# A change to a kernel

A Trainium2 kernel in raw Bass. Each change is traced through the code before it is run; then its result is given, and at the end why.

## The inputs

From the reference program:

~~~python
kernel_name = 'mk_xattn_ffn_d4_seqx_r4_7f59fb'
~~~

The reference program's inputs, by name, type and shape:

~~~text
x: float32 [4, 512, 512]
ctx_1024: float32 [4, 512, 256]
fside_BxSx2_0: float32 [4, 512, 2]
L0_xattn_in_proj_w: float32 [512, 256]
L0_xattn_conv_w: float32 [512, 4]
L0_xattn_conv_b: float32 [512]
L0_xattn_x_proj_w: float32 [48, 512]
L0_xattn_dt_proj_w: float32 [512, 16]
L0_xattn_dt_proj_b: float32 [512]
L0_xattn_A_log: float32 [512, 16]
L0_xattn_D: float32 [512]
L0_ffn_gate_W_packed: int32 [4096, 256]
L0_ffn_gate_scales: float32 [4096, 16]
L0_ffn_up_W_packed: int32 [4096, 256]
L0_ffn_up_scales: float32 [4096, 16]
L0_ffn_down_W_packed: int32 [512, 2048]
L0_ffn_down_scales: float32 [512, 128]
L1_xattn_Wq: float32 [512, 512]
L1_xattn_Wkv: float32 [256, 1024]
L1_xattn_Wout: float32 [512, 512]
L1_xattn_bout: float32 [512]
L1_ffn_w_gate: float32 [2048, 512]
L1_ffn_w_up: float32 [2048, 512]
L1_ffn_w_down: float32 [512, 2048]
L2_xattn_Wq: float32 [128, 256]
L2_xattn_bq: float32 [128]
L2_xattn_Wk: float32 [128, 256]
L2_xattn_bk: float32 [128]
L2_ffn_w1: float32 [2048, 512]
L2_ffn_g1: float32 [512]
L2_ffn_w2: float32 [2048, 512]
L2_ffn_g2: float32 [512]
L2_ffn_w3: float32 [512, 2048]
L2_ffn_g3: float32 [2048]
L3_xattn_in_proj_w: float32 [512, 256]
L3_xattn_conv_w: float32 [512, 1, 4]
L3_xattn_conv_b: float32 [512]
L3_xattn_x_proj_w: float32 [48, 512]
L3_xattn_dt_proj_w: float32 [512, 16]
L3_xattn_dt_proj_b: float32 [512]
L3_xattn_A_log: float32 [512, 16]
L3_xattn_D: float32 [512]
L3_ffn_W_gate: float32 [16, 512]
L3_ffn_W_qkv: float32 [1536, 512]
~~~

## The kernel

This version passes the check below. Parts that the changes do not touch are left out, as marked.

~~~python
from contextlib import ExitStack
import numpy as np
import concourse.bass as bass
from concourse import mybir
F32 = mybir.dt.float32
BF16 = mybir.dt.bfloat16
F16 = mybir.dt.float16
F32R = mybir.dt.float32r
I32 = mybir.dt.int32
ALU = mybir.AluOpType
ACT = mybir.ActivationFunctionType
AX = mybir.AxisListType
P = 128
B, L, D = 4, 512, 512
C = 256
NT = B * L // P
TB = L // P
KD = D // P
KC = C // P
BANK = 512
MAGIC = 1.5 * 2.0 ** 23
class Chain:
    def __init__(self, eng, sem):
        self.eng, self.sem, self.n, self.base = eng, sem, 0, 0
    def did(self, ins):
        ins.then_inc(self.sem, 1)
        self.n += 1
        return self.base + self.n
    def settle(self):
        self.eng.wait_ge(self.sem, self.base + self.n)
    def step(self, ins):
        self.did(ins)
        self.settle()
class Chip:
    def __init__(self, nc, ctx):
        self.nc, self.ctx, self.count = nc, ctx, 0
        self.X = self.sb("X", [P, NT, D])
        self.XN = self.sb("XN", [P, NT, D])
        self.ctxT = self.sb("ctxT", [P, KC, B * L])
        self.ident = self.sb("ident", [P, P])
        self.identb = self.sb("identb", [P, P], BF16)
        self.absmean = self.sb("absmean", [P, 6])
        self.loaded, self.stored = nc.alloc_semaphore("x_loaded"), nc.alloc_semaphore("output_stored")
        self.stores = 0
    def sb(self, name, shape, dt=F32, ctx=None):
        return (ctx or self.ctx).enter_context(self.nc.sbuf_tensor(name, shape, dt))
    def ps(self, name, shape, dt=F32, ctx=None):
        return (ctx or self.ctx).enter_context(self.nc.psum_tensor(name, shape, dt))
    def sem(self, name):
        return self.nc.alloc_semaphore(name)
    def run(self, stage, *args, **kw):
        with self.nc.cleanup_on_exit():
            stage(self, *args, **kw)
        self.nc.all_engine_barrier()
class ScanWeights:
    def __init__(self, chip, name, st, in_w, conv_w, conv_b, x_w, dt_w, dt_b, a_log, d_skip, rows=None, spare=None):
        self.EB, self.R, self.N, self.TAPS = in_w.shape[0] // P, dt_w.shape[1], a_log.shape[1], conv_w.shape[1]
        self.W = self.R + 2 * self.N
        self.in_w, self.x_w, self.dt_w, self.a_log = in_w, x_w, dt_w, a_log
        self.conv_w, self.vectors = conv_w, (conv_b, dt_b, d_skip)
        def sb(n, shape):
            return chip.sb(f"{name}_{n}", shape, F32, st)
        if rows:
# ... lines 64 to 70 stand in the diff
        self.a_in = sb("a_in", [P, self.EB, self.N])
        self.small = sb("small", [P, self.EB, self.TAPS + 3])
        self.s_rows, self.s_small = chip.sem(name + "_rows_loaded"), chip.sem(name + "_small_loaded")
    ROWS, SMALL = 48, 80
    def load_rows(self, sp):
        sp.dma_start(self.in_rows[:], self.in_w.rearrange("(e p) c -> p e c", p=P)).then_inc(self.s_rows, 16)
        sp.dma_start(self.x_rows[:], self.x_w).then_inc(self.s_rows, 16)
        sp.dma_start(self.dt_rows[:], self.dt_w.rearrange("(e p) c -> p e c", p=P)).then_inc(self.s_rows, 16)
    def load_small(self, sp):
        small, taps = self.small, self.TAPS
        sp.dma_start(self.a_in[:], self.a_log.rearrange("(e p) c -> p e c", p=P)).then_inc(self.s_small, 16)
        sp.dma_start(small[:, :, 0:taps], self.conv_w.rearrange("(e p) c -> p e c", p=P)).then_inc(self.s_small, 16)
        for i, v in enumerate(self.vectors):
# ... lines 84 to 97 stand in the diff
                     ).then_inc(self.s_half, 16)
def stage_start(chip, x, ctx_dram, weights, pos, freq, table):
    nc = chip.nc
    X, ctxT, ident = chip.X, chip.ctxT, chip.ident
    with ExitStack() as st:
        cn = chip.sb("ctx_rows", [P, NT, C], F32, st)
        pt = chip.ps("ctx_pt", [P, 2, 4, P], F32, st)
        A = pos.shape[2]
# ... lines 106 to 117 left out
        s_c = chip.sem("start_ctx")
        s_one, s_id, s_idb = chip.sem("start_zero"), chip.sem("start_ident"), chip.sem("start_identb")
# ... lines 120 to 122 left out
        def _(sp):
# ... lines 124 to 128 left out
            sp.dma_start(cn[:], ctx_dram.rearrange("b (t p) c -> p (b t) c", p=P)).then_inc(s_c, 16)
# ... lines 130 to 136 left out
        def _(pool):
            pool.memset(ident[:], 0.0).then_inc(s_one, 1)
            pool.wait_ge(s_one, 1)
# ... lines 140 to 142 left out
        def _(pe):
# ... lines 144 to 150 left out
            pe.wait_ge(s_c, 16)
# ... lines 152 to 193 left out
class Norm:
    def __init__(self, chip, name, st, eps=1e-5):
        self.chip, self.X, self.XN, self.eps = chip, chip.X, chip.XN, eps
        self.statistics = chip.sb(name + "_stats", [P, NT, 6], F32, st)
        self.mv = chip.sb(name + "_mv", [P, NT, 2], F32, st)
        self.std, self.rstd, self.shift = (chip.sb(f"{name}_{n}", [P, NT], F32, st) for n in ("std", "rstd", "shift"))
        self.epst = chip.sb(name + "_eps", [P, 1], F32, st)
        self.s_st, self.s_mv, self.s_eps, self.s_std, self.s_rs, self.s_sh, self.s_xa, self.s_xd = (
            chip.sem(f"{name}_{n}") for n in (
                "stats", "mv", "eps", "std", "rstd", "shift", "xn_act", "xn_dve"))
# ... lines 204 to 217 left out
    def root(self, act):
        act.wait_ge(self.s_eps, 1)
        act.wait_ge(self.s_mv, NT)
        act.activation(self.std[:], self.mv[:, :, 1], ACT.Sqrt, bias=self.epst[:]).then_inc(self.s_std, 1)
# ... lines 222 to 228 left out
    def even_rows(self, dve):
        for t in range(0, NT, 2):
            dve.tensor_scalar(self.XN[:, t, :], self.X[:, t, :], self.mv[:, t, 0:1], self.rstd[:, t:t + 1],
                              ALU.subtract, ALU.mult).then_inc(self.s_xd, 1)
    def odd_rows(self, act):
        act.wait_ge(self.s_sh, 1)
        for t in range(1, NT, 2):
            act.activation(self.XN[:, t, :], self.X[:, t, :], ACT.Identity, bias=self.shift[:, t:t + 1],
                           scale=self.rstd[:, t:t + 1]).then_inc(self.s_xa, 1)
# ... lines 238 to 252 left out
def stage_mamba(chip, name, bc_dram, weights, then=None, given=None):
    nc, X, XN, ctxT, ident = chip.nc, chip.X, chip.XN, chip.ctxT, chip.ident
    EB, R, N, TAPS, W = weights.EB, weights.R, weights.N, weights.TAPS, weights.W
    EH = EB // 2
    FIRST, NB = 1 if given else 0, B + 1 if then else B
    NU = 2 * N
    with ExitStack() as st:
        def sb(n, shape, dt=F32):
            return chip.sb(f"{name}_{n}", shape, dt, st)
# ... lines 262 to 268 stand in the diff
            return (nxt if b == B else weights).small
        skip, taps = sb("skip", [P, EB, P]), sb("taps", [P, EB, TAPS, P])
        xin = sb("xin", [P, EB, TAPS - 1 + L])
        xdbl, positive = sb("xdbl", [W, L]), XN[:, 3 * TB:4 * TB, :]
        u = [sb(f"u{i}", [P, EB, L]) for i in range(2)]
        delta, du = ([[at if given else sb(n + "0", [P, EH, L]), sb(n + "0_second", [P, EH, L])]] for n, at in (
            ("delta", given and given.delta), ("du", given and given.du)))
        for x, n in ((delta, "delta"), (du, "du")):
            x.append([sb(f"{n}1_{h}", [P, EH, L]) for h in range(2)])
        def tiles(x, b, e, count):
            return x[b % 2][e // EH][:, e % EH:e % EH + count, :]
        def tile(x, b, e):
            return x[b % 2][e // EH][:, e % EH, :]
        NH, NA, ND = 4, 3, 4
        dB = [sb(f"dB{i}", [P, EH, L])[:] for i in range(2)]
        dB += [XN[:, 2 * TB + 2 * i:2 * TB + 2 * i + 2, :] for i in range(2)]
        H = sb("H", [P, 2 * NH, L])
        HD, HP = ([H[:, i * NH + r, :] for r in range(NH)] for i in range(2))
        NS = 5
        BC = [sb(f"BC{i}", [P, 2, L]) for i in range(NS)]
        in_rows, x_rows, dt_rows = weights.in_rows, weights.x_rows, weights.dt_rows
# ... lines 290 to 296 stand in the diff
            return sum(own(i) for i in range(n))
        def gate(b):
            return XN[:, b % 2 * TB:(b % 2 + 1) * TB, :]
        s_wt, s_wc = sem("w_transposed"), sem("w_copied")
        s_wg, s_wgc, s_diag, s_park = sem("reweigh"), sem("reweigh_copied"), sem("diagonals"), sem("parked")
        s_given, s_gu = sem("given_second"), sem("given_u")
        s_a, s_skip, s_pad = sem("a"), sem("skip"), sem("padded")
        s_x, s_xin, s_conv, s_u = sem("x_proj_in"), sem("xin"), sem("conv"), sem("u")
# ... lines 305 to 311 stand in the diff
        s_ad, s_ap = sem("added_first"), sem("added_second")
        s_z, s_y0, s_yt, s_add = sem("gate"), sem("y_start"), sem("y_transposed"), sem("added")
        s_yz = [sem("gated_first"), sem("gated_second")]
# ... lines 315 to 323 stand in the diff
        def project_at(b):
            return (3, 4, 5, 6) if b < FIRST else PROJECT
        ITEMS = []
        if not given:
# ... lines 328 to 355 left out
        def _(sp):
            def park(i, h):
                rows = slice(h * EH, (h + 1) * EH)
                here = tiles((delta, du)[i - 1], B, h * EH, EH) if i else u[0][:, rows, :]
                sp.dma_start(parked[i][:, rows, :], here).then_inc(s_park, 16)
            def rows_of(b, k):
                n, src = b * NU + k, bc_parked if b < FIRST else bc_dram[b]
# ... lines 363 to 365 left out
                    sp.wait_ge(s_ho, owned(n - NS + 1))
                sp.dma_start(BC[n % NS][:], src.rearrange("(w n) t -> n w t", w=2)[k % N:k % N + 1].broadcast_to(
                    [P, 2, L])).then_inc(s_bc[n % NS], 16)
            if given:
# ... lines 370 to 376 stand in the diff
                    sp.dma_start(out[0][1][:], parked[i][:, EH:EB, :]).then_inc(s_given, 16)
                sp.dma_start(u[0][:, EH:EB, :], parked[0][:, EH:EB, :]).then_inc(s_gu, 16)
            for b in range(NB):
                if b >= FIRST:
                    sp.wait_ge(s_dblc, b + 1)
                    sp.dma_start(bc_parked if b == B else bc_dram[b], xdbl[R:W, :]).then_inc(s_bcd, 16)
                    sp.wait_ge(s_bcd, 16 * (b + 1 - FIRST))
                if b == B:
                    sp.wait_ge(s_du, NB * EB)
                    sp.wait_ge(s_del, NB * EB)
# ... lines 387 to 397 left out
        def first_weights(pe):
            pe.wait_ge(weights.s_rows, weights.ROWS)
# ... lines 400 to 407 left out
            pe.wait_ge(s_skip, EB)
            pe.wait_ge(s_diag, EB * TAPS)
            pe.wait_ge(s_pad, 2)
        @block.tensor
        def _(pe):
            if given:
                for sem_, count in ((s_x, EB), (s_conv, EB), (s_dbl, 1), (s_dt, EB), (s_sum, EB)):
                    pe.sem_inc(sem_, count)
            else:
                first_weights(pe)
            def free_bank(n):
# ... lines 419 to 423 left out
                elif kind == "project":
                    pe.wait_ge(s_xin, b * EB + i + 1)
                elif kind == "conv":
                    pe.wait_ge(s_u, b * EB + i + 1)
                elif kind == "xdbl":
                    pe.wait_ge(s_dblc, b + 1)
                elif kind == "step":
                    pe.wait_ge(s_relu, b * EB + i + 1)
                elif kind == "sum":
                    pe.wait_ge(s_del, b * EB + i + 1)
                    pe.wait_ge(s_du, b * EB + i + 1)
                else:
                    pe.wait_ge(s_add, b * TB + i + 1)
            def work(kind, b, i):
                out = bank(kind, b, i)
                free_bank(PLACE[kind, b, i])
                if kind == "reweigh":
                    pe.wait_ge(nxt.s_rows, nxt.ROWS)
# ... lines 442 to 457 left out
                elif kind == "conv":
                    pe.wait_ge(s_xin, b * EB + i + 1)
                    if given:
                        pe.wait_ge(s_pad, 2)
                        pe.wait_ge(s_diag, EB * TAPS)
                    elif b == B:
                        pe.wait_ge(s_diag, 2 * EB * TAPS)
                    for k in range(TAPS):
                        m = pe.matmul(out, taps[:, i, k, :], xin[:, i, k:k + L], start=(k == 0), stop=(k == TAPS - 1))
                    m.then_inc(s_conv, 1)
                elif kind == "xdbl":
                    pe.wait_ge(s_u, (b + 1) * EB)
                    for e in range(EB):
                        m = pe.matmul(out[0:W], x_T[:, e, :], u[b % 2][:, e, :], start=(e == 0), stop=(e == EB - 1))
                    m.then_inc(s_dbl, 1)
                elif kind == "step":
                    pe.wait_ge(s_dblc, b + 1)
# ... lines 475 to 484 stand in the diff
                        pe.wait_ge(s_yz[j], 2 * (b + 1))
                    for e in range(EB):
                        m = pe.transpose(out[:, e * P:(e + 1) * P], gate(b)[:, e, i * P:(i + 1) * P], ident[:])
                    m.then_inc(s_yt, 1)
            def y_start(b, h, j):
                if 2 * b + h:
                    pe.wait_ge(s_yz[j], 2 * b + h)
                elif given:
                    pe.wait_ge(s_skip, EB)
                if b < FIRST:
# ... lines 495 to 510 left out
            for b in range(B):
                for k in range(NU):
# ... lines 513 to 518 left out
                    if n >= 2 and k % N != 2:
                        add_pool(n - 2)
                    if k % N == GATED[0]:
                        y_start(b, k // N, 0)
                        add_dve(n - 1)
                    if k % N:
                        add_dve(n)
            for n in range(B * NU - 2, B * NU):
                add_pool(n)
            for item in ITEMS[-TB:]:
# ... lines 529 to 541 stand in the diff
                act.copy(in_T[:], ps_w[:, 0:KC, :]).then_inc(s_wc, 1)
                act.copy(x_T[:], ps_y[:, 0, 0:EB * W].rearrange("p (e w) -> p e w", e=EB)).then_inc(s_wc, 1)
                act.copy(dt_T[:], ps_y[0:R, 1, :]).then_inc(s_wc, 1)
            act.wait_ge(s_pad, 2)
            def reweigh(b, i):
# ... lines 547 to 550 left out
                elif i == KC:
                    act.copy(x_T[:], out[:, 0:EB * W].rearrange("p (e w) -> p e w", e=EB)).then_inc(s_wgc, 1)
                else:
                    act.copy(dt_T[:], out[0:R]).then_inc(s_wgc, 1)
# ... lines 555 to 561 stand in the diff
                act.wait_ge(s_conv, b * EB + e + 1)
                if b == B:
                    act.wait_ge(nxt.s_small, nxt.SMALL)
                if b >= 2:
                    act.wait_ge(s_du, (b - 1) * EB)
                    act.wait_ge(s_y0, EB * (b - 1))
                act.activation(u[b % 2][:, e, :], bank("conv", b, e), ACT.Silu,
                               bias=small(b)[:, e, TAPS:TAPS + 1]).then_inc(s_u, 1)
            def gates(b, h):
# ... lines 571 to 573 left out
                for e in range(h * EH, (h + 1) * EH):
                    t = b * TB + e
                    act.activation(gate(b)[:, e, :], X[:, t, :], ACT.Silu, bias=norm.shift[:, t:t + 1],
                                   scale=norm.rstd[:, t:t + 1]).then_inc(s_z, 1)
            def copy_xdbl(b):
                act.wait_ge(s_dbl, b + 1)
                if b > FIRST:
                    act.wait_ge(s_bcd, 16 * (b - FIRST))
                    act.wait_ge(s_dt, b * EB)
                act.copy(xdbl[:], bank("xdbl", b, 0)[0:W]).then_inc(s_dblc, 1)
            def step(b, e):
                act.wait_ge(s_dt, b * EB + e + 1)
                if b:
                    act.wait_ge(s_sum, b * EB)
                act.activation(tile(delta, b, e), bank("step", b, e), ACT.Abs,
                               bias=small(b)[:, e, TAPS + 1:TAPS + 2]).then_inc(s_ab, 1)
                act.activation(positive[:, e, :], bank("step", b, e), ACT.Relu,
                               bias=small(b)[:, e, TAPS + 1:TAPS + 2]).then_inc(s_relu, 1)
            def exp_part(b, h):
                rows = slice(h * EH, (h + 1) * EH)
# ... lines 594 to 603 stand in the diff
                act.copy(tile(delta, b, e), bank("sum", b, e)).then_inc(s_del, 1)
            if not given:
                for e in range(EB):
                    copy_in(0, e)
                for e in range(EB):
                    silu(0, e)
                copy_xdbl(0)
                for e in range(EB):
                    step(0, e)
# ... lines 613 to 619 stand in the diff
            for b in range(B):
                act.wait_ge(s_del, (b + 1) * EB)
# ... lines 622 to 629 stand in the diff
                        reweigh(b, i)
                    if b + 1 < NB:
                        if k - LAG in project_at(b):
                            copy_in(b + 1, project_at(b).index(k - LAG))
                        if k in SILU:
                            for e in range(2):
                                silu(b + 1, 2 * SILU.index(k) + e)
                        if k - LAG == XDBL:
                            copy_xdbl(b + 1)
                        if k - LAG in STEP:
# ... lines 640 to 649 stand in the diff
                            act.wait_ge(s_sc, i - NA + 1)
                        act.activation(dA[:, i % NA, :], tile(delta, b, e), ACT.Exp,
                                       scale=a_neg[:, e, k % N:k % N + 1]).then_inc(s_dA, 1)
        @block.gpsimd
        def _(pool):
# ... lines 655 to 657 left out
                pool.wait_ge(s_sc, 2 * n + 2)
                pool.tensor_tensor(HP[n % NH], HP[n % NH], BC[n % NS][:, 1, :], ALU.mult).then_inc(s_hp, 1)
            for b in range(B):
                for k in range(NU):
# ... lines 662 to 668 stand in the diff
                        pool.wait_ge(s_sc, 2 * (n - ND + 1))
                    row = given.B[:] if n < FIRST else BC[n % NS][:, 0:1, :]
                    pool.tensor_tensor(dB[n % ND][:], tiles(du, b, h * EH, EH), row.broadcast_to([P, EH, L]),
                                       ALU.mult).then_inc(s_dB, 1)
                    if n >= 2:
                        product(n - 2)
            for n in range(B * NU - 2, B * NU):
# ... lines 676 to 682 stand in the diff
            def diagonals(e, values):
# ... lines 684 to 708 stand in the diff
                dve.tensor_tensor(tile(du, b, e), bank("sum", b, e), u[b % 2][:, e, :], ALU.mult).then_inc(s_du, 1)
            def gated(half, j):
                b, h = half // 2, half % 2
                dve.wait_ge((s_ad, s_ap)[j], (half + 1) * N)
                dve.wait_ge(s_z, EB * (b + 1))
                at = gate(b)[:, h * EH + j, :]
                dve.tensor_tensor(at, at, ps_y[:, j, :], ALU.mult).then_inc(s_yz[j], 1)
            def add_y(b, t):
                dve.wait_ge(s_yt, b * TB + t + 1)
                at = X[:, b * TB + t, :]
                dve.tensor_tensor(at, at, bank("turn", b, t), ALU.add).then_inc(s_add, 1)
            def first_scan(n):
# ... lines 721 to 725 left out
                dve.tensor_tensor_scan(ps_H[:], dA[:, 2 * n % NA, :], dB[n % ND][:, 0, :], 0.0,
                                       ALU.mult, ALU.add).then_inc(s_sc, 1)
            def second_scan(n, out):
# ... lines 729 to 733 left out
                dve.tensor_tensor_scan(out, dA[:, (2 * n + 1) % NA, :], dB[n % ND][:, 1, :], 0.0,
                                       ALU.mult, ALU.add).then_inc(s_sc, 1)
# ... lines 736 to 740 left out
                dve.tensor_tensor(HD[n % NH], ps_H[:], BC[n % NS][:, 1, :], ALU.mult).then_inc(s_hd, 1)
            def second_product(n):
                dve.wait_ge(s_sc, 2 * n + 2)
                if n >= NH:
# ... lines 745 to 752 stand in the diff
            for b in range(B):
                for k in range(NU):
                    if b < FIRST and MOMENT <= k < MOMENT + NT // 2:
                        norm.moment(dve, 2 * (k - MOMENT))
                        norm.moment(dve, 2 * (k - MOMENT) + 1)
                    if b < FIRST and k == MOMENT + NT // 2:
# ... lines 759 to 778 stand in the diff
                        first_product(n)
                        second_scan(n, ps_H[:])
                        second_product(n)
                    else:
                        second_scan(n, HP[n % NH])
                        first_product(n)
            for j in range(EH):
# ... lines 786 to 788 left out
def transpose_norm(chip, name, xnT, preload=lambda sp: None, rows=False):
    XN, ident = chip.XN, chip.ident
# ... lines 791 to 830 left out
def split_norm_transposed(chip, name, high, low, preload):
    XN, ident = chip.XN, chip.ident
    with ExitStack() as st:
# ... lines 834 to 854 left out
        def _(act):
            norm.root(act)
            norm.odd_rows(act)
            for t in range(NT):
                act.wait_ge(s_t, t + 1)
                act.activation(at(high, t), bank(t), ACT.Copy, scale=X_UP).then_inc(s_h, 1)
        @block.vector
        def _(dve):
# ... lines 863 to 865 left out
            for t in range(NT):
                dve.wait_ge(s_h, t + 1)
                dve.scalar_tensor_tensor(out=at(low, t), in0=bank(t), scalar=X_UP, in1=at(high, t),
                                         op0=ALU.mult, op1=ALU.subtract).then_inc(s_l, 1)
def stage_ffn4(chip, name, parked, compact, table, ternary, gate_w, gate_s, up_w, up_s, down_w, down_s):
    nc, X, XN, ctxT, ident = chip.nc, chip.X, chip.XN, chip.ctxT, chip.ident
    F = gate_w.shape[0]
    G = F // 512
    R = 4
# ... lines 875 to 878 left out
    with ExitStack() as st:
        def sb(n, shape, dt=F32):
            return chip.sb(f"{name}_{n}", shape, dt, st)
        def sem(n):
            return chip.sem(f"{name}_{n}")
# ... lines 884 to 888 left out
        s_V, s_park, s_back = sem("V"), sem("context_parked"), sem("context_back")
        def load(sp, g, first=False):
# ... lines 891 to 901 left out
        spare = ctxT[:].rearrange("p k (i c) -> p (k i) c", c=256)
# ... lines 903 to 910 left out
        V = [XN[:, m * R:(m + 1) * R, :] for m in range(NM)]
        WH, WL = ([[sb(f"w{n}{i}_{m}", [P, R, 512], F16) for m in range(2)] for i in range(2)] for n in "hl")
        DH, DL = ([sb(f"wdown_{n}{i}", [P, R, 512], F32R) for i in range(2)] for n in ("high", "low"))
# ... lines 914 to 922 left out
        s_g, s_u, s_gel, s_int, s_dn = sem("gate"), sem("up"), sem("gelu"), sem("inter"), sem("down")
# ... lines 924 to 929 left out
        s_one, s_aw, s_abs = sem("ones"), sem("absolute_loaded"), sem("absolute")
# ... lines 931 to 934 left out
        TURN_INTO = {(g, q): (g * 14 - 14 + 2 * (q - 9), 2) for g in range(1, G - 1) for q in range(9, SLOTS)}
# ... lines 936 to 940 left out
        def _(sp):
# ... lines 942 to 962 left out
            for g in range(G):
                for q in range(SLOTS):
# ... lines 965 to 969 left out
                    z, count = TURN_INTO.get((g, q), (0, 0))
# ... lines 971 to 981 left out
        def dve_decode(dve, g, step, parked_wait=False):
# ... lines 983 to 1044 left out
        def _(pe):
# ... lines 1046 to 1064 left out
            def weights(g, m):
# ... lines 1066 to 1109 left out
        def _(act):
            act.sem_inc(s_gel, 1)
            act.sem_inc(s_wt, 2)
            def group(g, gb, prepare, first=False):
                for q in range(SLOTS):
# ... lines 1115 to 1119 left out
                    act.activation(gel, ps_g[:], ACT.Gelu_apprx_tanh,
                                   scale=back[gb][:, 0, q % 4:q % 4 + 1]).then_inc(s_gel, 1)
# ... lines 1122 to 1171 left out
        def _(dve):
# ... lines 1173 to 1182 left out
            def thresholds(j):
                _, _, small, factor = ternary[j]
# ... lines 1185 to 1205 left out
            def group(g, gb, prepare, first=False):
                for q in range(SLOTS):
# ... lines 1208 to 1231 left out
                    z, count = TURN_INTO.get((g, q), (0, 0))
# ... lines 1233 to 1254 left out
def stage_mix(chip, name, wq, bq, wk, bk):
    nc, X, XN, ctxT, ident = chip.nc, chip.X, chip.XN, chip.ctxT, chip.ident
    DH = wq.shape[0]
    with ExitStack() as st:
        def sb(n, shape, dt=F32):
            return chip.sb(f"{name}_{n}", shape, dt, st)
        def sem(n):
            return chip.sem(f"{name}_{n}")
        w_rows, wT, bias = sb("w_rows", [DH, 2, C]), sb("wT", [P, 2, KC, DH]), sb("bias", [DH, 2])
        qkT = sb("qkT", [DH, 2, L])
        rows = sb("rows", [P, TB, D])
# ... lines 1266 to 1272 left out
        s_qk, s_qc, s_e, s_top, s_exp, s_inv, s_att = (sem(n) for n in (
            "qk", "qk_copied", "energy", "top", "exp", "inverse", "attention"))
        s_rows, s_t, s_tc, s_o, s_f = (sem(n) for n in ("rows", "t", "t_copied", "out", "folded"))
# ... lines 1276 to 1367 left out
    def __init__(self, nc, name, hd, k_heads, chunks, causal):
        self.H, self.hd, self.KH, self.chunks, self.causal = 16, hd, k_heads, chunks, causal
        self.U = B * (D // hd) // self.H
        self.VH = k_heads
        self.scale = float(hd) ** -0.5
        self.ROWS = len(chunks[0]) * hd
        assert self.ROWS + 2 <= P
        self.q = nc.dram_tensor(name + "_q_parts", (self.U, 3, self.H * hd, L), BF16).ap()
        self.k = nc.dram_tensor(name + "_k_parts", (self.U, 3, self.KH * hd, L), BF16).ap()
        self.v = nc.dram_tensor(name + "_v", (self.U, P, TB, self.VH * (hd + 1)), F32).ap()
        self.m = nc.dram_tensor(name + "_max", (self.U, 2, 2, self.H // 2, L), BF16).ap()
class UnitBuffers:
    def __init__(self, chip, name, hs, st):
        self.hs = hs
        V = hs.hd + 1
        VP = -(-V // 32) * 32
        rows = [hs.ROWS + 2] + [hs.ROWS] * (len(hs.chunks) - 1)
        self.q = [chip.sb(f"{name}_q_{c}", [r, hs.H, L], BF16, st) for c, r in enumerate(rows)]
        self.k = [chip.sb(f"{name}_k_{c}", [r, hs.KH, L], BF16, st) for c, r in enumerate(rows)]
        self.v = chip.sb(name + "_v", [P, TB, hs.KH * V + VP - V], F32, st)
        self.s_in = chip.sem(name + "_stack")
        self.parts = sum(len(c) for c in hs.chunks) + 1
        self.loads = 2 * self.parts - 1
    def load(self, sp, u, part=None):
# ... lines 1392 to 1403 left out
def attention_core(chip, name, hs, first, add, spare, out=None, parked=None, restore=None):
    nc, X, XN, ident, identb = chip.nc, chip.X, chip.XN, chip.ident, chip.identb
    U, H, hd, KH, NCH, ROWS = hs.U, hs.H, hs.hd, hs.KH, len(hs.chunks), hs.ROWS
    V = hd + 1
# ... lines 1408 to 1410 left out
    NB = 3
# ... lines 1412 to 1414 left out
        def sb(n, shape, dt=F32):
            return chip.sb(f"{name}_{n}", shape, dt, st)
        def sem(n):
            return chip.sem(f"{name}_{n}")
# ... lines 1419 to 1437 left out
        s_one, s_mask = sem("ones"), sem("mask")
# ... lines 1439 to 1462 left out
        def tile(u, g, p, e, j):
            return (pairs(u, g, p) * G + e) * 2 + j
# ... lines 1465 to 1715 left out
def stage_attention(chip, name, hs, table, wq, wkv, wout, bout):
    nc, X, XN, ctxT, ident = chip.nc, chip.X, chip.XN, chip.ctxT, chip.ident
    V = hs.hd + 1
    NH = D // hs.hd
    x_dram = nc.dram_tensor(name + "_x", (P, NT, D), F32).ap()
    s_park, s_back = chip.sem(name + "_x_parked"), chip.sem(name + "_x_back")
# ... lines 1722 to 1728 left out
        def sb(n, shape, dt=F32, c=st):
            return chip.sb(f"{name}_{n}", shape, dt, c)
        def sem(n):
            return chip.sem(f"{name}_{n}")
        W, wv, s_w = {"q": sb("wq", [P, KD, D]), "k": sb("wk", [P, KC, D])}, sb("wv", [P, KC, D]), sem("w")
# ... lines 1734 to 1756 left out
        s_one, s_pv, s_vc = sem("ones"), sem("v"), sem("v_copied")
# ... lines 1758 to 1879 left out
        w, bias = chip.sb(name + "_w", [P, KD, D], F32, st), chip.sb(name + "_bias", [P, D], F32, st)
# ... lines 1881 to 1910 left out
def stage_routed_attention(chip, name, hs, w_gate, w_qkv, out):
    nc, X, XN, ident = chip.nc, chip.X, chip.XN, chip.ident
    NH, hd = w_gate.shape[0], hs.hd
    V = hd + 1
# ... lines 1915 to 1917 left out
        def sb(n, shape, dt=F32):
            return chip.sb(f"{name}_{n}", shape, dt, st)
        def sem(n):
            return chip.sem(f"{name}_{n}")
# ... lines 1922 to 1974 left out
        s_g, s_ch, s_top, s_e = sem("g"), sem("chain"), sem("gtop"), sem("gexp")
# ... lines 1976 to 2123 left out
    def __init__(self, chip, name, st, gains):
        self.gains = gains[0:2]
        self.rows = chip.sb(name + "_rows", [1, 2, D], F32, st)
        self.first = chip.sb(name + "_first", [P, D], F32, st)
        self.one = chip.sb(name + "_one", [1, P], F32, st)
        self.spread = chip.ps(name + "_spread", [P, 2, D], F32, st)
        self.s_rows, self.s_one, self.s_spread, self.s_first = (
            chip.sem(f"{name}_{n}") for n in ("rows", "one", "spread", "first"))
# ... lines 2132 to 2142 left out
def ternary_weights(chip, name, mats, first, wT, wscale, gained, peak, squares, xqT):
    nc = chip.nc
    with ExitStack() as st:
        def sb(n, shape, dt=F32):
            return chip.sb(f"{name}_{n}", shape, dt, st)
        def sem(n):
            return chip.sem(f"{name}_{n}")
# ... lines 2150 to 2162 left out
        s_ch, s_ln, s_t, s_cp = sem("chain"), sem("ln"), sem("t"), sem("copied")
# ... lines 2164 to 2271 left out
def quantised_input(chip, name, gained, wscale, m, squares, xqT, gsc):
    nc, XN = chip.nc, chip.XN
# ... lines 2274 to 2280 left out
    with ExitStack() as st:
        def sb(n, shape, dt=F32):
            return chip.sb(f"{name}_{n}", shape, dt, st)
        def sem(n):
            return chip.sem(f"{name}_{n}")
# ... lines 2286 to 2291 left out
        s_c, s_r, s_t, s_cp = sem("chain"), sem("r"), sem("t"), sem("copied")
# ... lines 2293 to 2363 left out
def stage_bitffn(chip, name, mats, first, gains=None, ahead=lambda sp: None):
    nc, X, XN = chip.nc, chip.X, chip.XN
# ... lines 2366 to 2369 left out
    with ExitStack() as st0:
# ... lines 2371 to 2380 left out
        st = st0.enter_context(ExitStack())
        def sb(n, shape, dt=F32):
            return chip.sb(f"{name}_{n}", shape, dt, st)
        def sem(n):
            return chip.sem(f"{name}_{n}")
# ... lines 2386 to 2400 left out
        s_g, s_u, s_sig, s_h = sem("gate"), sem("up"), sem("act"), sem("h")
        s_hg, s_ss, s_rt, s_c, s_q = sem("h_gained"), sem("squares"), sem("root"), sem("chain"), sem("quantised")
# ... lines 2403 to 2454 left out
        def _(act):
            act.sem_inc(s_sig, 2)
            act.sem_inc(s_hc, 1)
            def gate(t, c, p):
# ... lines 2459 to 2462 left out
                act.activation(sig[c % 2][:], ps_g[:, c % 2, :], ACT.Silu if gains else ACT.Sigmoid,
                               scale=gsel[p][:, 0:1]).then_inc(s_sig, 1)
            def root(t, p):
                if gains:
# ... lines 2467 to 2472 left out
                    act.activation(sm[p][:, 1:2], sm[p][:, 0:1], ACT.Sqrt, scale=1.0 / F,
                                   bias=eps[:]).then_inc(s_rt, 1)
# ... lines 2475 to 2510 left out
        def _(dve):
# ... lines 2512 to 2521 left out
            def chunk(t, p, c):
                n = t * NC + c
                dve.wait_ge(s_u, n + 1)
# ... lines 2525 to 2531 left out
            def quantise(t, p, part):
# ... lines 2533 to 2558 left out
                else:
                    ch.settle()
                    dve.wait_ge(s_ht, t + 1)
                    dve.tensor_scalar(hq[p][:], r1, -MAGIC, 127.0, ALU.add, ALU.min).then_inc(s_q, 1)
            def fold(t, p):
                dve.wait_ge(s_d, t + 3)
                x = X[:, bass.ds(t, 1), :].rearrange("p o d -> p (o d)")
                dve.scalar_tensor_tensor(out=x, in0=ps_d[:], scalar=dsc[p][:], in1=x,
                                         op0=ALU.mult, op1=ALU.add).then_inc(s_f, 1)
            def tile(t, p, last=False, first=False):
                for c in range(NC):
                    if c < 3:
                        quantise(t, p, c)
                    if not last:
                        chunk(t + 1, 1 - p, c)
                if not first:
                    fold(t - 1, 1 - p)
                if not last:
                    pick(t + 2, p)
# ... lines 2578 to 2590 left out
def mamba_args(a, layer):
    names = ("in_proj_w", "conv_w", "conv_b", "x_proj_w", "dt_proj_w", "dt_proj_b", "A_log", "D")
    got = [a[f"{layer}_xattn_{n}"] for n in names]
    if len(got[1].shape) == 3:
        got[1] = got[1].rearrange("e o t -> e (o t)")
    return got
def build(nc, a, out):
    with ExitStack() as ctx:
        chip = Chip(nc, ctx)
        bc = nc.dram_tensor("bc_rows", (B, 32, L), F32).ap()
        ready = [nc.dram_tensor(f"ready_{n}", (P, 4, L), F32).ap() for n in ("u", "delta", "du")]
        bc_ready = nc.dram_tensor("bc_ready", (32, L), F32).ap()
        compact = nc.dram_tensor("rope_rows", (2, P, P), F32).ap()
        table = nc.dram_tensor("rope_spread", (2, P, B * L), F32).ap()
        with ExitStack() as held:
            weights = ScanWeights(chip, "m0", held, *mamba_args(a, "L0"))
            chip.run(stage_start, a["x"], a["ctx_1024"], weights, a["fside_BxSx2_0"], a["freq"], compact)
            later = ScanWeights(chip, "m0_next", held, *mamba_args(a, "L3"), rows=weights)
            chip.run(stage_mamba, "m0", bc, weights, then=(later, ready, bc_ready))
        names = ("gate_W_packed", "gate_scales", "up_W_packed", "up_scales", "down_W_packed", "down_scales")
        parked = nc.dram_tensor("ctx_parked", (P, KC, B * L), F32).ap()
        weights = [a["L1_ffn_w_" + n] for n in ("gate", "up", "down")] + [a["L2_ffn_w" + n] for n in "123"]
        signs = [nc.dram_tensor(f"ternary{j}", w.shape, BF16).ap() for j, w in enumerate(weights)]
        rules = [(1e-5, 0.5)] * 3 + [(1e-8, float(np.arctanh(0.5)))] * 3
        ternary = [(w, t, *rule) for w, t, rule in zip(weights, signs, rules)]
        chip.run(stage_ffn4, "f0", parked, compact, table, ternary, *[a["L0_ffn_" + n] for n in names])
        heads = Heads(nc, "a1", D // 32, 16, ONE_PASS, False)
        names = ("Wq", "Wkv", "Wout", "bout")
        chip.run(stage_attention, "a1", heads, table, *[a["L1_xattn_" + n] for n in names])
# ... lines 2620 to 2629 stand in the diff
_INS = ['x',
        'ctx_1024',
        'fside_BxSx2_0',
        'L0_xattn_in_proj_w',
# ... lines 2634 to 2673 left out
def kernel(**inputs):
# ... lines 2675 to 2680 left out
    for name in _INS:
        a = _np.ascontiguousarray(inputs[name])
        arrays[f"in_{name}_dram"] = a
        args[name] = nc.dram_tensor(f"in_{name}_dram", a.shape, _mybir.dt.from_np(a.dtype), kind="ExternalInput").ap()
    half = 4
# ... lines 2686 to 2690 left out
    args["freq"] = nc.dram_tensor("in_freq_dram", freq.shape, _mybir.dt.float32, kind="ExternalInput").ap()
# ... lines 2692 to 2695 left out
~~~

## The check

Each version is built for the chip and then run in the instruction-level simulator with its race detector on. The run must end, and the outputs must be finite and agree with the reference within bounds. A version can fail by a data race, a semaphore race, a deadlock, NaN or inf, wrong values, a read of memory that it has not written, or a refusal by the build. The simulator fills memory that was never written with NaN and refuses most reads of bytes that still belong to an earlier tile.

## Change 1, to the kernel above

~~~diff
--- before.py
+++ after.py
@@ -64,7 +64,8 @@
             self.in_rows, self.x_rows, self.dt_rows = rows.in_rows, rows.x_rows, rows.dt_rows
         elif spare is not None:
             self.in_rows = spare[:, 1:3, :].rearrange("p t (two c) -> p (t two) c", two=2)
-            self.x_rows, self.dt_rows = spare[0:self.W, 0, :], sb("dt_rows", [P, self.EB, self.R])
+            self.x_rows, self.dt_rows = spare[0:self.W, 0, :], spare[:, 3, 0:self.EB * self.R].rearrange(
+                "p (e r) -> p e r", r=self.R)
         else:
             self.in_rows, self.x_rows = sb("in_rows", [P, self.EB, C]), sb("x_rows", [self.W, self.EB * P])
             self.dt_rows = sb("dt_rows", [P, self.EB, self.R])
@@ -84,14 +85,13 @@
             sp.dma_start(small[:, :, taps + i:taps + i + 1], v.rearrange("(e p o) -> p e o", p=P, o=1),
                          allow_slow_non_contiguous=True).then_inc(self.s_small, 16)
 class FirstHalf:
-    def __init__(self, chip, name, st, parked, bc_parked, a_log, half):
-        self.parked, self.bc_parked, self.a_log, self.half = parked, bc_parked, a_log, half
+    def __init__(self, chip, name, st, weights, parked, bc_parked, half):
+        self.weights, self.parked, self.bc_parked, self.half = weights, parked, bc_parked, half
         self.delta, self.du = (chip.sb(f"{name}_early_{n}", [P, half, L], F32, st) for n in ("delta", "du"))
         self.B = chip.sb(name + "_early_B", [P, 1, L], F32, st)
-        self.a_in = chip.sb(name + "_early_a", [P, 2 * half, a_log.shape[1]], F32, st)
         self.s_half = chip.sem(name + "_early")
     def load(self, sp):
-        sp.dma_start(self.a_in[:], self.a_log.rearrange("(e p) c -> p e c", p=P)).then_inc(self.s_half, 16)
+        self.weights.load_small(sp)
         for i, out in ((1, self.delta), (2, self.du)):
             sp.dma_start(out[:], self.parked[i][:, 0:self.half, :]).then_inc(self.s_half, 16)
         sp.dma_start(self.B[:], self.bc_parked[0:1].rearrange("(o n) t -> n o t", o=1).broadcast_to([P, 1, L])
@@ -262,7 +262,7 @@
         def sem(n):
             return chip.sem(f"{name}_{n}")
         in_T, x_T, dt_T = sb("in_T", [P, KC, EB * P]), sb("x_T", [P, EB, W]), sb("dt_T", [R, EB * P])
-        a_in, a_neg = given.a_in if given else weights.a_in, sb("a_neg", [P, EB, N])
+        a_in, a_neg = weights.a_in, sb("a_neg", [P, EB, N])
         parked, bc_parked = then[1:] if then else (given.parked, given.bc_parked) if given else (None, None)
         nxt = then[0] if then else weights
         def small(b):
@@ -290,7 +290,7 @@
         norm = Norm(chip, name + "_norm", st)
         ps_y, ps_w = chip.ps(name + "_y", [P, EH, L], F32, st), chip.ps(name + "_w", [P, 2, L], F32, st)
         dA, ps_H = chip.ps(name + "_dA", [P, NA, L], F32, st), chip.ps(name + "_H_bank", [P, L], F32, st)
-        OWN = (9,)
+        OWN = (5, 12)
         def own(n):
             return n % N in OWN
         def owned(n):
@@ -305,7 +305,7 @@
         s_dbl, s_dblc, s_bcd = sem("xdbl"), sem("xdbl_copied"), sem("bc_stored")
         s_relu = sem("relu")
         s_dt, s_ab, s_e, s_ln = sem("dt"), sem("dt_abs"), sem("dt_exp"), sem("dt_ln")
-        s_c, s_err, s_sum, s_del, s_du = sem("dve_chain"), sem("log_error"), sem("summed"), sem("delta"), sem("du")
+        s_one, s_back, s_sum, s_del, s_du = sem("one_more"), sem("one_less"), sem("summed"), sem("delta"), sem("du")
         s_bc = [sem(f"bc_loaded{i}") for i in range(NS)]
         s_dA, s_dB, s_sc = sem("dA"), sem("dB"), sem("scanned")
         s_hd, s_hp, s_ho = sem("product_dve"), sem("product_pool"), sem("product_own")
@@ -315,9 +315,10 @@
         block = st.enter_context(nc.Block())
         GATED = (1, 3)
         PROJECT, TURN, CONV, XDBL, STEP = (0, 1, 2, 3), (5, 6, 11, 12), (7, 8, 9, 10), 13, (16, 17, 18, 19)
-        SILU, EXP, LOG, ERROR, SUM = (10, 13), (21, 22), (22, 23), (22, 24), (23, 24, 26, 27)
-        LAG, TIMES_U, COPY_SUM = 3, 2, 4
-        DIAGONAL, MOMENT, ROOT, INVERSE, GATES = 1, 4, 13, 13, (15, 17)
+        SILU, EXP, ONE, BACK, LOG = (10, 13), (21, 22), (22, 23), (23, 24), 24
+        SUM, TIMES_U, COPY_SUM = (24, 25, 27, 28), (26, 27, 29, 30), (28, 29, 31, 31)
+        LAG = 3
+        DIAGONAL, MOMENT, ROOT, INVERSE, GATES = 3, 1, 11, 11, (13, 15)
         REWEIGH = {(0, 1): (0, 1), (0, 2): (2, 3)} if given else {(2, k): (i,) for i, k in enumerate((20, 21, 22, 25))} if then else {}
         REWEIGH_LAG = 1 if given else 3
         DIAGONALS = {(0, DIAGONAL + e): e for e in range(EB)} if given else {(2, 20 + e): e for e in range(EB)} if then else {}
@@ -370,7 +371,6 @@
                 for k in range(NS - 1):
                     rows_of(0, k)
                 sp.dma_start(u[0][:, 0:EH, :], parked[0][:, 0:EH, :]).then_inc(s_gu, 16)
-                weights.load_small(sp)
                 weights.load_rows(sp)
                 rows_of(0, NS - 1)
                 for out, i in ((du, 2), (delta, 1)):
@@ -475,10 +475,11 @@
                     pe.matmul(out, dt_T[:, i * P:(i + 1) * P], xdbl[0:R, :], start=True, stop=True).then_inc(s_dt, 1)
                 elif kind == "sum":
                     pe.wait_ge(s_relu, b * EB + i + 1)
+                    pe.wait_ge(s_back, 2 * b + i // EH + 1)
                     pe.wait_ge(s_ln, 2 * b + i // EH + 1)
-                    pe.wait_ge(s_err, 2 * b + i // EH + 1)
-                    pe.matmul(out, ident[:], tile(delta, b, i), start=True, stop=False)
+                    pe.matmul(out, ident[:], xin[:, i, TAPS - 1:], start=True, stop=False)
                     pe.matmul(out, ident[:], tile(du, b, i), start=False, stop=False)
+                    pe.matmul(out, ident[:], tile(delta, b, i), start=False, stop=False)
                     pe.matmul(out, ident[:], positive[:, i, :], start=False, stop=True).then_inc(s_sum, 1)
                 else:
                     for j in range(EH):
@@ -529,13 +530,10 @@
                 work(*item)
         @block.scalar
         def _(act):
-            if given:
-                act.wait_ge(given.s_half, 64)
-            else:
-                act.wait_ge(weights.s_small, weights.SMALL)
+            act.wait_ge(weights.s_small, weights.SMALL)
             act.activation(a_neg[:], a_in[:], ACT.Exp).then_inc(s_a, 1)
             if given:
-                for sem_, count in ((s_xin, EB), (s_u, EB), (s_dblc, 1), (s_ab, EB), (s_relu, EB), (s_e, 2), (s_ln, 2), (s_del, EB)):
+                for sem_, count in ((s_xin, EB), (s_u, EB), (s_dblc, 1), (s_ab, EB), (s_relu, EB), (s_e, 2), (s_one, 2), (s_back, 2), (s_ln, 2), (s_del, EB)):
                     act.sem_inc(sem_, count)
             else:
                 act.wait_ge(s_wt, 1)
@@ -555,7 +553,7 @@
             def copy_in(b, e):
                 act.wait_ge(s_x, b * EB + e + 1)
                 if b:
-                    act.wait_ge(s_err, 2 * b)
+                    act.wait_ge(s_sum, b * EB)
                     act.wait_ge(s_conv, b * EB)
                 act.copy(xin[:, e, TAPS - 1:], bank("project", b, e)).then_inc(s_xin, 1)
             def silu(b, e):
@@ -594,10 +592,19 @@
                 act.wait_ge(s_ab, b * EB + (h + 1) * EH)
                 act.wait_ge(s_conv, (b + 1) * EB)
                 act.activation(xin[:, rows, TAPS - 1:], tiles(delta, b, h * EH, EH), ACT.Exp, scale=-1.0).then_inc(s_e, 1)
-            def log_part(b, h):
+            def one_more(b, h):
                 rows = slice(h * EH, (h + 1) * EH)
                 act.wait_ge(s_e, 2 * b + h + 1)
-                act.activation(tiles(delta, b, h * EH, EH), xin[:, rows, TAPS - 1:], ACT.Ln, bias=1.0).then_inc(s_ln, 1)
+                act.activation(tiles(du, b, h * EH, EH), xin[:, rows, TAPS - 1:], ACT.Identity, bias=1.0).then_inc(s_one, 1)
+            def one_less(b, h):
+                rows = slice(h * EH, (h + 1) * EH)
+                act.wait_ge(s_one, 2 * b + h + 1)
+                act.activation(tiles(du, b, h * EH, EH), tiles(du, b, h * EH, EH), ACT.Identity, scale=-1.0, bias=1.0).then_inc(s_back, 1)
+            def log_part(b):
+                act.wait_ge(s_e, 2 * (b + 1))
+                for h in range(2):
+                    act.activation(tiles(delta, b, h * EH, EH), xin[:, h * EH:(h + 1) * EH, TAPS - 1:], ACT.Ln,
+                                   bias=1.0).then_inc(s_ln, 1)
             def copy_sum(b, e):
                 act.wait_ge(s_sum, b * EB + e + 1)
                 act.wait_ge(s_du, b * EB + e + 1)
@@ -613,7 +620,10 @@
                 for h in range(2):
                     exp_part(0, h)
                 for h in range(2):
-                    log_part(0, h)
+                    one_more(0, h)
+                for h in range(2):
+                    one_less(0, h)
+                log_part(0)
                 norm.root(act)
                 for e in range(EB):
                     copy_sum(0, e)
@@ -622,8 +632,8 @@
                 for k in range(NU):
                     if given and b == 0 and k == ROOT:
                         norm.root(act)
-                    if b < FIRST and k == N:
-                        act.wait_ge(s_given, 32)
+                    if b < FIRST and k % N == 0:
+                        act.wait_ge(s_given if k else given.s_half, 32 if k else 48)
                     if k in (GATES if b < FIRST else SILU):
                         gates(b, (GATES if b < FIRST else SILU).index(k))
                     for i in REWEIGH.get((b, k - REWEIGH_LAG), ()):
@@ -640,10 +650,26 @@
                             step(b + 1, STEP.index(k - LAG))
                         if k in EXP:
                             exp_part(b + 1, EXP.index(k))
-                        if k in LOG:
-                            log_part(b + 1, LOG.index(k))
-                        if k - COPY_SUM in SUM:
-                            copy_sum(b + 1, SUM.index(k - COPY_SUM))
+                        if k in ONE:
+                            one_more(b + 1, ONE.index(k))
+                        if k in BACK:
+                            one_less(b + 1, BACK.index(k))
+                        if k == LOG:
+                            log_part(b + 1)
+                        for e in range(EB):
+                            if k == COPY_SUM[e]:
+                                copy_sum(b + 1, e)
+                    if given and b == 0 and k == 1:
+                        for e in range(EB):
+                            act.activation(skip[:, e, :], ident[:], ACT.Copy,
+                                           scale=weights.small[:, e, TAPS + 2:TAPS + 3]).then_inc(s_skip, 1)
+                    if (b, k) in DIAGONALS:
+                        act.wait_ge(nxt.s_small, nxt.SMALL)
+                        if then:
+                            act.wait_ge(s_conv, B * EB)
+                        e = DIAGONALS[b, k]
+                        for i in range(TAPS):
+                            act.activation(taps[:, e, i, :], ident[:], ACT.Copy, scale=nxt.small[:, e, i:i + 1]).then_inc(s_diag, 1)
                     for j in range(EH):
                         i, e = 2 * (b * NU + k) + j, k // N * EH + j
                         if i >= NA:
@@ -662,7 +688,7 @@
                     n, h = b * NU + k, k // N
                     pool.wait_ge(s_du, b * EB + (h + 1) * EH)
                     if b < FIRST and k % N == 0:
-                        pool.wait_ge(s_given if h else given.s_half, 32 if h else 64)
+                        pool.wait_ge(s_given if h else given.s_half, 32 if h else 48)
                     if n >= FIRST:
                         pool.wait_ge(s_bc[n % NS], 16 * (n // NS + 1))
                     if n >= ND:
@@ -676,7 +702,6 @@
                 product(n)
         @block.vector
         def _(dve):
-            ch = Chain(dve, s_c)
             dve.memset(xin[:, :, 0:TAPS - 1], 0.0).then_inc(s_pad, 1)
             dve.wait_ge(s_a, 1)
             dve.tensor_scalar(a_neg[:], a_neg[:], -1.0, None, ALU.mult).then_inc(s_pad, 1)
@@ -684,25 +709,18 @@
                 for k in range(TAPS):
                     dve.tensor_scalar(taps[:, e, k, :], ident[:], values[:, e, k:k + 1], None, ALU.mult).then_inc(s_diag, 1)
             dve.wait_ge(weights.s_small, weights.SMALL)
-            for e in range(EB):
-                dve.tensor_scalar(skip[:, e, :], ident[:], weights.small[:, e, TAPS + 2:TAPS + 3], None,
-                                  ALU.mult).then_inc(s_skip, 1)
-                if not given:
+            if not given:
+                for e in range(EB):
+                    dve.tensor_scalar(skip[:, e, :], ident[:], weights.small[:, e, TAPS + 2:TAPS + 3], None,
+                                      ALU.mult).then_inc(s_skip, 1)
                     diagonals(e, weights.small)
             if given:
-                for sem_, count in ((s_err, 2), (s_du, EB)):
-                    dve.sem_inc(sem_, count)
+                dve.sem_inc(s_du, EB)
             dve.wait_ge(s_pad, 2)
             if given:
                 norm.begin(dve)
             else:
                 norm.moments(dve)
-            def log_error(b, h):
-                rows = slice(h * EH, (h + 1) * EH)
-                ex, t = xin[:, rows, TAPS - 1:], tiles(du, b, h * EH, EH)
-                dve.wait_ge(s_e, 2 * b + h + 1)
-                ch.step(dve.tensor_scalar(t, ex, 1.0, -1.0, ALU.add, ALU.add))
-                dve.tensor_tensor(t, ex, t, ALU.subtract).then_inc(s_err, 1)
             def times_u(b, e):
                 dve.wait_ge(s_sum, b * EB + e + 1)
                 dve.wait_ge(s_u, b * EB + e + 1)
@@ -745,8 +763,6 @@
                     dve.wait_ge(s_ap, n - NH + 1)
                 dve.tensor_tensor(HP[n % NH], ps_H[:], BC[n % NS][:, 1, :], ALU.mult).then_inc(s_ho, 1)
             if not given:
-                for h in range(2):
-                    log_error(0, h)
                 norm.inverse(dve)
                 for e in range(EB):
                     times_u(0, e)
@@ -759,20 +775,13 @@
                         norm.aggregate(dve)
                     if b < FIRST and k == INVERSE:
                         norm.inverse(dve)
-                    if (b, k) in DIAGONALS:
-                        if then:
-                            dve.wait_ge(nxt.s_small, nxt.SMALL)
-                            dve.wait_ge(s_conv, B * EB)
-                        diagonals(DIAGONALS[b, k], nxt.small)
                     if k % N in GATED and b * 2 + k // N:
                         gated(b * 2 + k // N - 1, GATED.index(k % N))
                     if b and k - 2 in TURN:
                         add_y(b - 1, TURN.index(k - 2))
                     if b + 1 < NB:
-                        if k in ERROR:
-                            log_error(b + 1, ERROR.index(k))
-                        if k - TIMES_U in SUM:
-                            times_u(b + 1, SUM.index(k - TIMES_U))
+                        if k in TIMES_U:
+                            times_u(b + 1, TIMES_U.index(k))
                     n = b * NU + k
                     first_scan(n)
                     if own(n):
@@ -2620,10 +2629,10 @@
         chip.run(stage_bitffn, "f1", signs[0:3], 0)
         chip.run(stage_mix, "a2", *[a["L2_xattn_" + n] for n in ("Wq", "bq", "Wk", "bk")])
         with ExitStack() as held:
-            early = FirstHalf(chip, "m3", held, ready, bc_ready, a["L3_xattn_A_log"], 2)
+            weights = ScanWeights(chip, "m3", held, *mamba_args(a, "L3"), spare=chip.XN[:, 3 * TB:4 * TB, :])
+            early = FirstHalf(chip, "m3", held, weights, ready, bc_ready, 2)
             chip.run(stage_bitffn, "f2", signs[3:6], 3, [a["L2_ffn_g" + n] for n in "123"], ahead=early.load)
-            chip.run(stage_mamba, "m3", bc, ScanWeights(chip, "m3", held, *mamba_args(a, "L3"),
-                                                           spare=chip.XN[:, 3 * TB:4 * TB, :]), given=early)
+            chip.run(stage_mamba, "m3", bc, weights, given=early)
         heads = Heads(nc, "f3", D // 16, 1, TWO_PASSES, True)
         chip.run(stage_routed_attention, "f3", heads, a["L3_ffn_W_gate"], a["L3_ffn_W_qkv"], out)
         chip.run(stage_end, out)
~~~

### Trace

1. The diff, hunk by hunk.
 - `dt_rows` moves from its own buffer into `spare[:, 3, 0:EB*R]`, which is XN slot 15.
 - `FirstHalf` drops its `a_in` and calls `weights.load_small`, so `s_half` loses 16.
 - `a_in` is always `weights.a_in`.
 - `OWN` becomes (5, 12).
 - `s_c` and `s_err` give way to `s_one` and `s_back`.
 - The schedule constants change.
 - `load_small` leaves the m3 stage.
 - PE "sum" gains a fourth matmul, reading `xin`.
 - ACT gets new start waits, `one_more`, `one_less`, a joined `log_part`, and the given-case `skip` and `taps` writes.
 - `copy_in` waits on `s_sum`.
 - The pool wait falls from 64 to 48.
 - DVE loses `log_error`, the given-case skip and the later diagonals.
 - `build` creates the weights before f2.

2. Sizes: `in_proj_w` has 512 rows, which gives EB = 4 and EH = 2. `bc_rows` has 32 rows, so N = 16 and NU = 32. `load_small` makes 2 + 3 DMAs, 80 = SMALL. `s_half` gets delta, du and B, 48. Both new waits match. f2 now holds `a_in` (256 B) and `small` (4*7*4 = 112 B), and loses the early `a_in` (256 B). Growth there is 112 B per partition before padding.

3. Can slot 15 be overwritten before `dt_rows` is read? `load_rows` fills it inside m3. In m3 the gates use XN slots 0..7 and dB uses 8..11. `positive` covers 12..15 and is first written by `step(1, e)` at k = 19..22, after `s_dt`. That matmul reads `dt_T`, made from `dt_rows` by a reweigh item at k = 2, and the Trainium skill (TensorE: Matmul & The Clock Gate) states that matmuls complete in program order. The slot is free by then. The views [P,EB,R] and `p e c` agree.

4. Who else may still read `du` when ACT writes `one_more(b+1, h)` at k = 22? That buffer belonged to batch b-1. ACT's dA at k = 21 waited `s_sc >= i-3`, a scan of batch b, which follows dB of batch b, which follows the pool's reads for b-1. Earlier copy_sum calls waited `s_sum` and `s_du`. For m3's b+1 = 2 the buffer is `given.du`, and the same chain covers batch 0. Reads and old writes are ordered.

5. Same-engine chains on ACT. `one_more` waits `s_e >= 2b+h+1`; `one_less` waits `s_one >= 2b+h+1`; `log_part` waits `s_e >= 2(b+1)` before replacing the delta which exp read. For b = 0, both halves: s_e 1,2, s_one 1,2, s_back 1,2, s_ln 1,2. In the given case ACT adds 2 to `s_one` and `s_back`, so b = 1 waits for 3 and 4. In-place `one_less` uses the same pattern for input and output.

6. Is the value right? du = 1 - fl(1+ex), so ex + du is the rounding error ex - (fl(1+ex) - 1), the old `log_error`. PE adds xin, du, delta and positive with start only on the first and stop only on the last. The accumulation group is whole, and every summand is present once.

7. `xin` is now read by PE until the last sum. The writer `copy_in(b, e)` waits `s_sum >= b*EB`, all sums of b-1, and `s_conv`. For m3's b = 1, PE's own `sem_inc` gives 4. `times_u` writes du only after `s_sum` for its e, and `copy_sum` writes delta after both `s_sum` and `s_du`. No reader is left uncovered.

8. Deadlock by the new slots? PE sum 0 at k = 24 needs ACT k = 24, which needs dA of k = 23, `s_sc >= 44`, scans through n = 21; their products need adds through n = 17, already issued. The `PLACE` lines are left out; take a two-bank ring as a test. Sum 2 at PE k = 27 then needs `copy_sum(0)` at ACT k = 28, which needs 52 scans (n <= 25) and DVE's `times_u(0)` at k = 26. Sum 3 at 28 needs ACT k = 29, scans through n = 26. `times_u(3)` at DVE k = 30 precedes `copy_sum(3)` at ACT k = 31, while dA through k = 29 is already issued. With reweigh at (2, 25), PE could wait at k = 25 for ACT k = 28: scans through 25 need `s_ap >= 22`, and PE has issued pool adds through 22. The count just closes.

9. Given start. ACT waits `s_small`, then at k = 0 `s_half >= 48`, before dA reads `given.delta`; at k = 16 it waits `s_given >= 32`. Skip is written at ACT k = 1 and PE's `y_start` waits `s_skip >= 4`. Taps are written at k = 3..6; PE conv starts at k = 7 and waits `s_diag >= 16`. `copy_in` runs at k = 6..9, ahead of conv 7..10. The loop closes without a cycle.

10. The norm: MOMENT = 1 covers k = 1..8, aggregate k = 9, root at ACT k = 11, inverse at DVE k = 11. Root needs scans only through n = 8, so DVE waiting for it is safe. Gates at 13 and 15 precede `gated` at k = 17.

11. In m0, ACT rewrites taps at (2, 20..23). `s_conv >= 16` means conv of b = 3 is done. DVE's first 16 `s_diag` increments were awaited by PE before conv, so ACT's 16 cannot meet that wait. Conv of b = 4 waits 32.

12. `OWN` at 5 and 12: `owned` counts generically, and `second_product` waits `s_ap >= n-NH+1`. Scan waits around `ps_H` are left out, so that order cannot be confirmed from them.

13. Operand rules: Identity with bias 1.0 resembles the Ln call. Copy with a [P,1] scale is new here; the Trainium skill (ScalarE activation tables) says scale may be an immediate or per-partition SBUF pointer, and notes special operand handling for Copy. No printed rule makes it illegal; a small build risk stays.

14. Weighing: counts, values and slots agree. The riskiest new access is PE's late read of `xin`, closed by `act.wait_ge(s_sum, b * EB)`. The residual risk lies in Copy's scale, hidden bank placement and the scan waits. The forecast is a pass.

Verdict before the run: it passes the check (chance of passing: 80 in 100).

### Result

The version passed the check. It also gave the right result on a Trainium2 chip.

## Why change 1 passed

A near version failed with a data race:

~~~text
RaceCondition: Single-core race (core 0)
READ(m3_early_delta) without proper synchronization with prior op WRITE(m3_early_delta) that updates m3_early to 16, but this READ only waited on m3_early >= 0 since its last clear or decrement (885 increments before that are not counted). The prior op is SDMA packets on HWDGE queue of SP (qSPDynamicHW) engines 0,1,2,3,4,5,6,7,8,9,10,11,12,13,14,15 (#753 on engine 0).
[cut]
~~~

From that version to this one:

~~~diff
--- before.py
+++ after.py
@@ -633,6 +633,6 @@
                     if given and b == 0 and k == ROOT:
                         norm.root(act)
-                    if b < FIRST and k == N:
-                        act.wait_ge(s_given, 32)
+                    if b < FIRST and k % N == 0:
+                        act.wait_ge(s_given if k else given.s_half, 32 if k else 48)
                     if k in (GATES if b < FIRST else SILU):
                         gates(b, (GATES if b < FIRST else SILU).index(k))
~~~

The easiest place to break is the first ACT read of the early buffers in m3. Change 1 removes the opening `act.wait_ge(given.s_half, 64)`. ACT's `s_del` wait is met by its own `act.sem_inc`, so it orders no DMA. At b = 0, k = 0 the `dA` activation reads `tile(delta, 0, e)`, which is `given.delta`, filled by a DMA that `early.load` issues on SP.

The line that keeps this right is `act.wait_ge(s_given if k else given.s_half, 32 if k else 48)` under `k % N == 0`. `s_half` receives 16 each for delta, du and B, and 48 is the full count, so all three have landed.

The near version waits only at `k == N`, on `s_given`. Its message fits: a read of `m3_early_delta` that waited on `m3_early >= 0`, against the SP DMA that raises it to 16, the first of the three. The message names no reader; it is likely that `dA` activation. Pool's own 48 wait does not order ACT.

The rule comes from the code and the message. The Trainium skill (DMA: Bandwidth & Descriptors) agrees that only the full semaphore count shows that the data landed.

The trace in hindsight. The forecast was right. Step 9 decided it: it places `s_half >= 48` before `dA` reads `given.delta`, and step 2 counts the 48. Step 14 ranks the late `xin` read as riskiest instead; that access is also closed, by `act.wait_ge(s_sum, b * EB)`.

Steps 4, 8 and 10 miscount one wait. `NA` is 3, so `act.wait_ge(s_sc, i - NA + 1)` waits for i-2, where step 4 says i-3. Step 8's 44 and 52 scans are therefore 45 and 53, its last bound (scans through n = 26) also takes in the first scan of n = 27, and step 10's root needs the first scan of n = 9 as well. The ordering in step 4 only gets stronger, and in step 10 that scan still comes before DVE's wait at k = 11. Step 8 also rests on an assumed two-bank ring, since the `PLACE` lines are left out, and on unprinted order within the PE loop. Step 12 leaves the `ps_H` scan waits open, and step 2's 112 B takes four taps as given.

The result settles the doubts over Copy's scale, bank placement, scan waits and space for this version, in the simulator and in the chip run's result.

To carry over. When a change drops an engine's opening wait on preloaded buffers, find that engine's first read of each buffer and check that the engine itself waits for the full recounted DMA total, or for another signal that proves those DMAs complete; a hand-made `sem_inc` with no such wait before it, or another engine's wait alone, does not stand in for it.
